# A change to a kernel

A Trainium2 kernel in raw Bass. Each change is traced through the code before it is run; then its result is given, and at the end why.

## The inputs

From the reference program:

~~~python
kernel_name = 'mk_recurrent_d2_jaxref_r8_f5a789'
~~~

The reference program's inputs, by name, type and shape:

~~~text
L0_attn_hidden_states: float32 [8, 1024, 128]
L0_attn_in_proj_w: float32 [512, 128]
L0_attn_conv_w: float32 [256, 4]
L0_attn_conv_b: float32 [256]
L0_attn_x_proj_w: float32 [96, 256]
L0_attn_dt_proj_w: float32 [256, 64]
L0_attn_dt_proj_b: float32 [256]
L0_attn_A_log: float32 [256, 16]
L0_attn_D: float32 [256]
L0_attn_out_proj_w: float32 [128, 256]
L0_ffn_expert_sel: float32 [16, 128]
L0_ffn_keys: float32 [16, 128, 32]
L0_ffn_values: float32 [16, 32, 128]
L0_ffn_route_scale: float32 [1]
L1_attn_W_left: float32 [256, 128]
L1_attn_conv_w: float32 [256, 1, 4]
L1_attn_conv_b: float32 [256]
L1_attn_W_delta: float32 [256, 256]
L1_attn_b_delta: float32 [256]
L1_attn_W_B: float32 [16, 256]
L1_attn_W_C: float32 [16, 256]
L1_attn_A_log: float32 [16]
L1_attn_W_right: float32 [256, 128]
L1_attn_ln_g: float32 [256]
L1_attn_ln_b: float32 [256]
L1_attn_W_out: float32 [128, 256]
L1_ffn_gate_w: float32 [8, 128]
L1_ffn_gate_b: float32 [8]
L1_ffn_expert_bias: float32 [8]
L1_ffn_w1: float32 [8, 128, 512]
L1_ffn_b1: float32 [8, 512]
L1_ffn_w2: float32 [8, 512, 128]
L1_ffn_b2: float32 [8, 128]
~~~

## The kernel

This version passes the check below. Parts that the changes do not touch are left out, as marked.

~~~python
from contextlib import ExitStack
import concourse.bass as bass
from concourse import mybir
ALU = mybir.AluOpType
ACT = mybir.ActivationFunctionType
AX = mybir.AxisListType
F32 = mybir.dt.float32
I32 = mybir.dt.int32
BF16 = mybir.dt.bfloat16
EXP_LN = "natural_log_exp_and_others"
P = 128
SEQS, LEN, DM = 8, 1024, 128
CH = 2
HALF = LEN // 2
TILES = LEN // P
NS = 16
UNITS = 2 * NS
TAPS = 4
RANK = 64
E0, K0, EH = 16, 4, 32
E1, FF = 8, 512
FB = FF // P
BLOCKS = LEN // P + E1 - 1
LAG = 2
AHEAD = 3
SENTINEL = 3.0e38
EPS = 1e-5
KAPPA = 0.807
GAMMA = 0.5 / KAPPA
LN_ERROR = 7e-8
def at_least(eng, sem, value):
    if isinstance(value, int) and value <= 0:
        return
    eng.wait_ge(sem, value)
def build(nc, T, out):
    ctx = ExitStack()
    with ctx:
        def sb(name, shape, dt=F32):
            return ctx.enter_context(nc.sbuf_tensor(name, shape, dt))
        def pb(name, n=512):
            return ctx.enter_context(nc.psum_tensor(name, [P, n], F32))
        def sem(name):
            return ctx.enter_context(nc.semaphore(name))
        x1_dram = T["x1"]
        ident = sb("ident", [P, P])
# ... lines 46 to 53 left out
        A = [sb(f"A{l}", [P, CH, NS]) for l in range(2)]
# ... lines 55 to 71 left out
        before = sb("before", [P, P], BF16)
# ... lines 73 to 89 left out
        xl = [sb(f"xl{q}", [P, CH, LEN]) for q in range(2)]
# ... lines 91 to 94 left out
        proj_rows = sb("proj_rows", [RANK + 2 * NS, LEN])
        parts = [sb(f"parts{q}", [96, LEN], BF16) for q in range(2)]
        rest = u[0:2 * NS, 0, :]
        mid = sb("mid", [2 * NS, LEN], BF16)
# ... lines 99 to 113 left out
        marks = sb("marks", [P, BLOCKS, E1])
        ones_e = sb("ones_e", [P, E1])
        zeros = block_y[0]
        blocks_of = sb("blocks_of", [P, E1])
        block_end = sb("block_end", [P, E1])
        first_slot = sb("first_slot", [P, E1])
        place = sb("place", [P, TILES, E1])
        place_sum = sb("place_sum", [P, TILES])
        expert_f = sb("expert_f", [P, BLOCKS])
        slot_of = [sb(f"slot_of{j}", [P, TILES], I32) for j in range(2)]
        block_expert = [sb(f"block_expert{j}", [P, BLOCKS], I32) for j in range(2)]
        decay = [sb(f"decay{j}", [P, LEN]) for j in range(4)]
        hs = [sb(f"hs{j}", [P, LEN]) for j in range(2)]
        c_sb = [sb(f"c_sb{j}", [P, LEN]) for j in range(4)]
        weighted = [sb(f"weighted{j}", [P, LEN]) for j in range(4)]
        c_dram = [nc.dram_tensor(f"c_rows{q}", (NS, LEN), F32, kind="Internal").ap() for q in range(2)]
        sp_a = [x_tok[:, :, :].rearrange("p a b -> p (a b)"), xn[:, :, :].rearrange("p a b -> p (a b)")]
        sp_e = [sb("sp_e", [P, LEN])[:, :], sum_tok[:, :, :].rearrange("p a b -> p (a b)")]
        sp_t = sb("sp_t", [P, LEN])[:, :]
        tap_rows = [weighted[l][:, :].rearrange("p (c t d) -> p c t d", c=CH, t=TAPS) for l in range(2)]
        ones_rows = hs[0][:, 0:P]
        shift_col = hs[0][:, P:P + CH * P].rearrange("p (c d) -> p c d", c=CH)
        out_mean = sb("out_mean", [P, TILES])
        out_squares = sb("out_squares", [P, TILES])
        out_r = sb("out_r", [P, TILES])
        b_ps = [pb(f"b_ps{j}", LEN) for j in range(2)]
        y_ps = pb("y_ps", LEN)
        side_ps = [pb(f"side_ps{j}") for j in range(2)]
        loaded, first_loaded = sem("loaded"), sem("first_loaded")
# ... lines 143 to 160 left out
        weighted_ready = sem("weighted_ready")
        summed = sem("summed")
# ... lines 163 to 171 left out
        silu_ready = sem("silu_ready")
        mid_ready, mid_copied = sem("mid_ready"), sem("mid_copied")
        lo_ready = sem("lo_ready")
        rows_ready = sem("rows_ready")
        abs_exp, low_ln, high_ln = sem("abs_exp"), sem("low_ln"), sem("high_ln")
        shifted, low_ready, log_ready, dt_ready = sem("shifted"), sem("low_ready"), sem("log_ready"), sem("dt_ready")
        u_ready, u_rest = sem("u_ready"), sem("u_rest")
        back_step1, back_done = sem("back_step1"), sem("back_done")
        back_act = sem("back_act")
        FRONT = [
            [(0, "tr0", 0), (0, "tr1", 1), (1, "x00", 0), (2, "x01", 1), (5, "logits", 0), (7, "x10", 0), (9, "x11", 0),
             (10, "z0", 1), (10, "z1", 0), (11, "z2", 1), (11, "z3", 0), (15, "proj0", 0), (17, "proj1", 0),
             (19, "dt00", 0), (21, "dt01", 0), (23, "dt10", 0), (25, "dt11", 0)],
            [(0, "tr0", 1), (1, "tr1", 1), (2, "logits", 1), (4, "x00", 1), (6, "x01", 1), (7, "ranks", 1), (9, "x10", 1),
             (11, "x11", 1), (12, "z0", 1), (14, "z1", 1), (16, "dt00", 1), (17, "z2", 1), (18, "z3", 1), (19, "dt01", 1),
             (20, "proj0", 1), (22, "proj1", 1), (23, "dt10", 1), (25, "dt11", 1)],
        ]
        BACK = [
            [(3, "yT0", 0), (3, "yT1", 1), (4, "yT2", 0), (4, "yT3", 1), (6, "out0", 1), (8, "out1", 1)],
            [(3, "yT0", 1), (5, "yT2", 1), (8, "yT1", 1), (10, "yT3", 1), (13, "out0", 1), (15, "out1", 1)],
        ]
        AT = [{n: k for k, n, _ in FRONT[f] + BACK[f]} for f in range(2)]
        AFTER_B = [{13, 15, 17, 19, 21, 23, 25}, {3, 8, 14, 16}]
        BLOCKS_AFTER_B = {14, 20, 21}
        FIRST_LOGITS, FFN_AT = 11, (12, 2)
        FFN = [(FFN_AT[0] + 2 * j, f"score{j}", 0) for j in range(TILES)] \
            + [(FFN_AT[0] + 2 * j + 1, f"turn{j}", 1) for j in range(TILES)] \
            + [(FFN_AT[0] + 2 * j + 2, f"values{j}", 1) for j in range(TILES)]
        BLOCK = []
        for i in range(BLOCKS + 1):
            BLOCK += [(2 * i, f"YT{i}", 0)] + ([(2 * i + 1, f"H{i}", 0)] if i < BLOCKS else [])
        def plan(like):
            return 0 if layer_at(like + 1) == 0 else 1
        def layer_at(seq):
            return None if seq < 0 or seq >= 2 * SEQS else int(seq >= SEQS)
        def uses(like):
            b, f = layer_at(like - 1), layer_at(like + 1)
            F = [] if f is None else list(FRONT[f])
            if like == -1:
                F = [v for v in F if v[1] != "logits"] + [(FIRST_LOGITS, n, j) for k, n, j in F if n == "logits"]
            U = [(k, 0, n, j) for k, n, j in (BLOCK if layer_at(like) == 1 else [])] \
                + [(k, 1, n, j) for k, n, j in (BACK[plan(like)] if b is not None else [])] + [(k, 2, n, j) for k, n, j in F] \
                + [(k, 3 if n[:4] == "scor" else 4, n, j) for k, n, j in (FFN if f == 0 else [])]
            return [(n, j) for k, _, n, j in sorted(U, key=lambda v: (v[0], v[1]))]
        BANKS = {like: [[n for n, b in uses(like) if b == j] for j in range(2)] for like in range(-1, 2 * SEQS + 1)}
        BEFORE = {like: [sum(len(BANKS[m][j]) for m in range(-1, like)) for j in range(2)] for like in BANKS}
        def use(B, name):
            g, like = B
            j = [j for j in range(2) if name in BANKS[like][j]][0]
            n = BEFORE[like][j] + BANKS[like][j].index(name) + 1
            return j, n + (0 if isinstance(g, int) else (g - like) * len(BANKS[like][j]))
        def fill(pe, B, name):
            j, count = use(B, name)
            at_least(pe, free[j], count - 1)
            return side_ps[j], full[j]
        def taken(eng, B, name):
            j, count = use(B, name)
            eng.wait_ge(free[j], count)
        def take(eng, B, name):
            j, count = use(B, name)
            eng.wait_ge(full[j], count)
            return side_ps[j], free[j]
        def wait_apart(dve, sem, value):
            dve.wait_ge(sem, value)
            dve.tensor_copy(idle[:, 1:2], idle[:, 0:1])
        block = ctx.enter_context(nc.Block())
        N_LOADS = 0
# ... lines 239 to 246 left out
        N_LOADS = 16 * (len(plain) + len(spreads) + 1)
# ... lines 248 to 250 left out
        def rows(ap, s):
            return ap.rearrange("(s j p) d -> s p j d", s=SEQS, p=P)[bass.ds(s, 1)].rearrange("a p j d -> p (a j) d")
        LAST_BACK = 24
        def sp_load_x(sp, layer, s, g):
            at_least(sp, log_ready, CH * (g - 1) + 1)
            sp.dma_start(x_tok[:, :, :], rows(x_src[layer], s)).then_inc(x_in, 16)
        def sp_back(sp, like, layer, s, g, k):
            if k == 1:
                sp.wait_ge(stored, 16 * (g + 2))
                sp.dma_start(x_back[:, :, :], rows(x_src[layer], s)).then_inc(x_back_in, 16)
            if k == S_ADD[plan(like)] + 1:
                sp.wait_ge(back_done, g + 1)
                sp.dma_start(rows(x_dst[layer], s), x_back[:, :, :]).then_inc(stored, 16)
        PER_BODY = [(BLOCKS + 1) // 2, BLOCKS // 2]
        def block_count(s, i):
            return PER_BODY[i % 2] * s + i // 2 + 1
        def sp_load_block(sp, B, s, par, i):
            j = i % 2
            if i == 0:
                sp.wait_ge(scattered, 16 * TILES * (s + 1))
            sp.dma_start(block_x[j][:, :], T[f"sorted_x{par}"][i * P:(i + 1) * P, :]).then_inc(block_in[j], 16)
            e = sp.value_load(block_expert[par][0:1, i:i + 1], min_val=0, max_val=E1 - 1)
            sp.dma_start(expert[j][:, :], T["experts"][bass.ds(e, 1)].rearrange("a p n -> p (a n)"))\
                .then_inc(expert_in[j], 16)
        def sp_blocks(sp, B, s, par, k):
            i = k // 2
            if k % 2 == 0 and 1 <= i <= BLOCKS:
                taken(sp, B, f"YT{i}")
                sp.dma_start(T[f"sorted_y{par}"][(i - 1) * P:i * P, :], block_y[(i - 1) % 2][:, :])\
                    .then_inc(block_out[(i - 1) % 2], 16)
            if k % 2 == 0 and i + 1 < BLOCKS:
                sp_load_block(sp, B, s, par, i + 1)
# ... lines 283 to 326 left out
        S_SCATTER, B_GATHER = 9, 1
        def pool_waits(pool, front, back, k):
            if front is not None and k == S_SCATTER:
                s = front
                pool.wait_ge(experts_ready, s + 1)
                pool.wait_ge(zeroed, 16 * 2 * (BLOCKS - 1))
                for j in range(2):
                    at_least(pool, block_in[j], 16 * PER_BODY[j] * (s - 1))
            if back is not None and k == B_GATHER:
                for j in range(2):
                    pool.wait_ge(block_out[j], 16 * PER_BODY[j] * (back + 1))
        def pool_indirect(pool, front, back, par, k):
            if front is not None and S_SCATTER <= k < S_SCATTER + TILES // 2:
                for n in range(2):
                    j = 2 * (k - S_SCATTER) + n
                    pool.indirect_dma_start(T[f"sorted_x{par}"], bass.IndirectOffsetOnAxis(slot_of[par][:, j:j + 1], 0),
                                            xn[:, j, :], None).then_inc(scattered, 16)
            if back is not None and B_GATHER <= k < B_GATHER + TILES // 2:
                for n in range(2):
                    j = 2 * (k - B_GATHER) + n
                    pool.indirect_dma_start(g_tok[par][:, j, :], None, T[f"sorted_y{par}"],
                                            bass.IndirectOffsetOnAxis(slot_of[par][:, j:j + 1], 0)).then_inc(gathered, 16)
        E_LOAD, E_MEAN, E_RSTD, E_SHIFT, E_NORM = 25, 27, 28, 29, (30, 31)
        S_GATE, S_SILU_X = (6, 2), (12, 12)
        S_SILU_Z, S_MUL, S_ADD = (12, 19), 21, (9, 22)
        S_REST, S_SP, S_U = (24, 23), ((22, 26), (21, 26)), (26, 25)
        def sp_front(sp, B, layer, s, g, q, k):
            if k == AT[layer]["proj1"] + 2:
                r = RANK if layer == 0 else 0
                sp.wait_ge(rows_ready, 2 * g + 2)
                sp.dma_start(c_dram[q], proj_rows[r + NS:r + 2 * NS, :]).then_inc(c_stored, 16)
            if layer == 1 and k == UNITS - 1:
                sp_load_block(sp, B, s, q, 0)
        def at(layer, k, names):
            return [n for n in names if AT[layer][n] == k]
        def logits_step(B, layer):
            return FIRST_LOGITS if B[1] == -1 else AT[layer]["logits"]
        def pe_logits(pe, B, layer, k):
            if k == logits_step(B, layer):
                if B[1] == -1:
                    pe.wait_ge(loaded, N_LOADS)
                bank, done = fill(pe, B, "logits")
                v, n = ((sel_w, E0), (gate_w, E1))[layer]
                for j in range(TILES):
                    mm = pe.matmul(bank[:, n * j:n * j + n], xnT[:, TAPS + j * P:TAPS + (j + 1) * P], v[:, :], start=True, stop=True)
                mm.then_inc(done, 1)
        def pe_front(pe, B, layer, s, g, q, k):
# ... lines 374 to 415 left out
            for name in at(layer, k, ("proj0", "proj1")):
                t = int(name[4])
                pe.wait_ge(silu_ready, g + 1)
                v, n = ((x_w, RANK + 2 * NS), (bc_w, 2 * NS))[layer]
                bank, done = fill(pe, B, name)
# ... lines 421 to 424 left out
            for name in at(layer, k, ("dt00", "dt01", "dt10", "dt11")):
# ... lines 426 to 431 left out
                else:
                    pe.wait_ge(silu_ready, g + 1)
                    for i in range(CH):
                        mm = pe.matmul(bank[:, :], delta_w[:, i, c * P:(c + 1) * P],
                                       xl[q][:, i, t * HALF:(t + 1) * HALF], start=(i == 0), stop=(i == CH - 1))
                mm.then_inc(done, 1)
        def pe_score(pe, B, k):
            j, off = divmod(k - FFN_AT[0], FFN_AT[1])
            if off == 0 and 0 <= j < TILES:
                bank, done = fill(pe, B, f"score{j}")
                pe.matmul(bank[:, :], xnT[:, TAPS + j * P:TAPS + (j + 1) * P], keys[:, :], start=True, stop=True).then_inc(done, 1)
        def pe_turn(pe, B, k):
            j, off = divmod(k - 1 - FFN_AT[0], FFN_AT[1])
# ... lines 445 to 483 left out
        def pool_norm(pool, g, k):
            if k == E_SHIFT:
                pool.wait_ge(rstd_ready, 2 * g + 2)
                at_least(pool, xn_ready, 2 * g)
                pool.tensor_tensor(nmr[:, :], minus_mean[:, :], rstd[:, :], ALU.mult).then_inc(nmr_ready, 1)
        def act_front(act, B, layer, s, g, q, k):
            for name in at(layer, k, ("tr0", "tr1")):
                n = int(name[2])
                bank, done = take(act, B, name)
                act.activation(xnT[:, TAPS + n * HALF:TAPS + (n + 1) * HALF], bank[:, :], ACT.Copy).then_inc(done, 1)
            for name in at(layer, k, ("x00", "x01", "x10", "x11")):
                c, t = int(name[1]), int(name[2])
                bank, done = take(act, B, name)
                act.activation(xl[q][:, c, t * HALF:(t + 1) * HALF], bank[:, :], ACT.Identity,
                               bias=conv_b[layer][:, c:c + 1]).then_inc(done, 1)
            for name in at(layer, k, ("z0", "z1", "z2", "z3")):
                b = int(name[1])
                bank, done = take(act, B, name)
                act.activation(zs[q][:, 2 * b:2 * b + 2, :], bank[:, :].rearrange("p (j d) -> p j d", j=2), ACT.Copy)\
                    .then_inc(done, 1)
            if layer == 0 and k == logits_step(B, 0):
                bank, done = take(act, B, "logits")
                act.activation(probs[:, :, 0:E0], bank[:, 0:TILES * E0].rearrange("p (j e) -> p j e", e=E0),
                               ACT.Exp, scale=-1.0).then_inc(done, 1)
            if k == S_REST[layer] + 1:
                act.wait_ge(rest_ready, g + 1)
                act.activation(mid[:, :], rest, ACT.Copy).then_inc(mid_ready, 1)
                act.wait_ge(mid_ready, g + 1)
                act.activation(parts[q][2 * NS:4 * NS, :], mid[:, :], ACT.Copy).then_inc(mid_copied, 1)
            for name in at(layer, k, ("dt00", "dt01", "dt10", "dt11")):
                c, t = int(name[2]), int(name[3])
                if c == t == 0 and layer_at(B[1] - 1) is not None:
                    taken(act, B, "out1")
                if c == 1 and t == 0 and layer == 1:
                    act.wait_ge(scattered, 16 * TILES * (s + 1))
                cols = slice(t * HALF, (t + 1) * HALF)
                bank, done = take(act, B, name)
                act.activation(sp_a[c][:, cols], bank[:, :], ACT.Abs, bias=dt_bs[layer][:, c:c + 1], scale=1 / GAMMA)
                act.activation(dt[q][:, c, cols], bank[:, :], ACT.Relu, bias=dt_b[layer][:, c:c + 1]).then_inc(done, 1)
            for c in range(CH):
                n = CH * g + c + 1
                if k == S_SP[layer][c] + 2:
                    act.wait_ge(shifted, n)
                    act.activation(sp_a[c], sp_t, ACT.Exp, scale=-GAMMA).then_inc(low_ready, 1)
                if k == S_SP[layer][c]:
                    if c == 1:
                        at_least(act, back_done, B[0])
                    taken(act, B, f"dt{c}1")
                    act.activation(sp_e[c], sp_a[c], ACT.Exp, scale=-GAMMA).then_inc(abs_exp, 1)
                    act.wait_ge(abs_exp, n)
                    act.activation(sp_t, sp_e[c], ACT.Ln, bias=1.0, scale=KAPPA).then_inc(low_ln, 1)
                    act.activation(sp_e[c], sp_e[c], ACT.Ln, bias=1.0).then_inc(high_ln, 1)
            for name in at(layer, k, ("proj0", "proj1")):
                t = int(name[4])
                r = RANK if layer == 0 else 0
                if t == 0:
                    at_least(act, c_stored, 16 * g)
                    at_least(act, b_ready, UNITS * (g - 1))
                cols = slice(t * HALF, (t + 1) * HALF)
                bank, done = take(act, B, name)
                act.activation(proj_rows[0:r + 2 * NS, cols], bank[0:r + 2 * NS, :], ACT.Copy).then_inc(rows_ready, 1)
                act.activation(parts[q][0:2 * NS, cols], bank[r:r + 2 * NS, :], ACT.Copy).then_inc(done, 1)
        def act_silu(act, g, like, k):
            f = plan(like)
            x, z = k == S_SILU_X[f] and like + 1 < 2 * SEQS, k == S_SILU_Z[f]
            if not x and not z:
                return
            B, q, layer = (g, like), (like + 1) % 2, layer_at(like + 1)
            if x:
                taken(act, B, "x11")
                for c in range(CH):
                    i = act.activation(xl[q][:, c, :], xl[q][:, c, :], ACT.Silu)
                i.then_inc(silu_ready, 1)
            if z and layer is not None:
                for name in (("z2", "z3"), ("z3",))[layer]:
                    taken(act, B, name)
                for n in range(2):
                    act.activation(zs[q][:, 4 * n:4 * n + 4, :], zs[q][:, 4 * n:4 * n + 4, :], ACT.Silu)
            if z and layer_at(like) == 0:
                taken(act, (g - 1, like - 1) if like != 1 else (g - 1, 1), "values7")
                act.activation(g_tok[like % 2][:, :, :], g_tok[like % 2][:, :, :], ACT.Silu).then_inc(g_ready, 1)
            if z and layer_at(like - 1) == 1:
                act.wait_ge(gathered, 16 * TILES * (g - SEQS))
                act.activation(g_tok[(like - 1) % 2][:, :, :], g_tok[(like - 1) % 2][:, :, :], ACT.Silu).then_inc(g_ready, 1)
            nc.scalar.preload_act_table_set(EXP_LN)
        def act_turn(act, B, s, q, k):
            j, off = divmod(k - 1 - FFN_AT[0], FFN_AT[1])
            if off == 0 and 0 <= j < TILES:
                bank, done = take(act, B, f"turn{j}")
                if j >= 2:
                    taken(act, B, f"values{j - 2}")
                act.activation(scoredT[j % 2], bank[:, :], ACT.Copy).then_inc(done, 1)
            j, off = divmod(k - 2 - FFN_AT[0], FFN_AT[1])
            if off == 0 and 0 <= j < TILES:
                bank, done = take(act, B, f"values{j}")
                if j == 0:
                    at_least(act, back_done, s - 1)
                act.activation(g_tok[q][:, j, :], bank[:, 0:DM], ACT.Copy).then_inc(done, 1)
        def gate_step(B, layer):
            return FIRST_LOGITS if B[1] == -1 else S_GATE[layer]
        def dve_score(dve, B, s, k):
            j, off = divmod(k - FFN_AT[0], FFN_AT[1])
            if off == 0 and 0 <= j < TILES:
                if j == 0:
                    dve.wait_ge(gate_step0, 9 * s + 9)
                bank, done = take(dve, B, f"score{j}")
                if j >= 2:
                    take(dve, B, f"turn{j - 2}")
                dve.scalar_tensor_tensor(scored[j % 2].rearrange("p (e h) -> p e h", h=EH),
                                         bank[:, :].rearrange("p (e h) -> p e h", h=EH), 0.0,
                                         share[:, j, :].unsqueeze(2).to_broadcast([P, E0, EH]),
                                         ALU.max, ALU.mult).then_inc(done, 1)
        def dve_front(dve, B, layer, s, g, q, k):
            if layer == 0 and k == gate_step(B, 0):
                n = 9 * s
                taken(dve, B, "logits")
                dve.tensor_scalar(replaced[:, :, 0:E0], probs[:, :, 0:E0], 1.0, None, ALU.add).then_inc(gate_step0, 1)
                dve.wait_ge(gate_step0, n + 1)
                dve.reciprocal(probs[:, :, 0:E0], replaced[:, :, 0:E0]).then_inc(gate_step0, 1)
# ... lines 603 to 608 left out
            if layer == 0 and k == gate_step(B, 0) + 1:
# ... lines 610 to 616 left out
                dve.scalar_tensor_tensor(share[:, :, :], replaced[:, :, 0:E0], 0.0, probs[:, :, 0:E0], ALU.is_lt,
                                         ALU.mult).then_inc(gate_step0, 1)
                dve.wait_ge(gate_step0, n + 6)
                dve.tensor_reduce(share_sum[:, :], share[:, :, :], AX.X, ALU.add).then_inc(gate_step0, 1)
                dve.wait_ge(gate_step0, n + 7)
                dve.tensor_scalar(share_sum[:, :], share_sum[:, :], 1e-9, None, ALU.max).then_inc(gate_extra, 1)
                dve.wait_ge(gate_extra, 2 * s + 1)
                dve.reciprocal(share_sum[:, :], share_sum[:, :]).then_inc(gate_step0, 1)
                dve.wait_ge(gate_step0, n + 8)
                dve.tensor_scalar(share_sum[:, :], share_sum[:, :], route[:, 0:1], None, ALU.mult).then_inc(gate_extra, 1)
                dve.wait_ge(gate_extra, 2 * s + 2)
                dve.tensor_tensor(share[:, :, :], share[:, :, :],
                                  share_sum[:, :].unsqueeze(2).to_broadcast([P, TILES, E0]), ALU.mult).then_inc(gate_step0, 1)
            if layer == 1 and k == S_GATE[1]:
                n = 5 * s
                bank, done = take(dve, B, "logits")
                logits = probs[:, :, E1:2 * E1]
                dve.tensor_tensor(logits, bank[:, 0:TILES * E1].rearrange("p (j e) -> p j e", e=E1),
                                  gate_b[:, :].unsqueeze(1).to_broadcast([P, TILES, E1]), ALU.add).then_inc(done, 1)
                taken(dve, B, "logits")
                dve.tensor_tensor(logits, logits,
                                  expert_bias[:, :].unsqueeze(1).to_broadcast([P, TILES, E1]), ALU.add).then_inc(gate_step1, 1)
                wait_apart(dve, gate_step1, n + 1)
                for j in range(TILES):
# ... lines 641 to 653 left out
            if layer == 1 and k == AT[1]["ranks"]:
# ... lines 655 to 658 left out
                dve.wait_ge(slot_step, n + 1)
                dve.tensor_reduce(blocks_of[:, :], marks[:, 0:E1, :], AX.X, ALU.add).then_inc(slot_step, 1)
                dve.wait_ge(slot_step, n + 2)
                dve.tensor_tensor_scan(block_end[:, :], ones_e[:, :], blocks_of[:, :], 0.0, ALU.mult,
                                       ALU.add).then_inc(slot_step, 1)
                dve.wait_ge(slot_step, n + 3)
                dve.tensor_tensor(first_slot[:, :], block_end[:, :], blocks_of[:, :], ALU.subtract).then_inc(slot_step, 1)
                bank, done = take(dve, B, "ranks")
                dve.wait_ge(slot_step, n + 4)
                dve.scalar_tensor_tensor(place[:, :, :], first_slot[:, :].unsqueeze(1).to_broadcast([P, TILES, E1]), float(P),
                                         bank[:, 0:TILES * E1].rearrange("p (j e) -> p j e", e=E1), ALU.mult,
                                         ALU.add).then_inc(done, 1)
                taken(dve, B, "ranks")
                dve.tensor_tensor(place[:, :, :], place[:, :, :], onehot[:, :, :], ALU.mult).then_inc(place_step, 1)
                dve.wait_ge(place_step, 2 * s + 1)
                dve.tensor_reduce(place_sum[:, :], place[:, :, :], AX.X, ALU.add).then_inc(place_step, 1)
                dve.wait_ge(place_step, 2 * s + 2)
                at_least(dve, gathered, 16 * TILES * (s - 1))
                dve.tensor_copy(slot_of[q][:, :], place_sum[:, :]).then_inc(slots_ready, 1)
            if layer == 1 and k == AT[1]["ranks"] + 1:
                n = 3 * s
                dve.tensor_tensor(marks[:, :, :], block_end[:, :].unsqueeze(1).to_broadcast([P, BLOCKS, E1]),
                                  tile_numbers[:, :, :], ALU.is_le).then_inc(expert_step, 1)
                dve.wait_ge(expert_step, 2 * s + 1)
                dve.tensor_reduce(expert_f[:, :], marks[:, :, :], AX.X, ALU.add).then_inc(expert_step, 1)
                dve.wait_ge(expert_step, 2 * s + 2)
                for j in range(2):
                    at_least(dve, expert_in[j], 16 * PER_BODY[j] * (s - 1))
                dve.tensor_scalar(block_expert[q][:, :], expert_f[:, :], float(E1 - 1), None, ALU.min)\
                    .then_inc(experts_ready, 1)
            if k == S_REST[layer]:
                r = RANK if layer == 0 else 0
                for t in range(2):
                    taken(dve, B, f"proj{t}")
                dve.tensor_tensor(rest, proj_rows[r:r + 2 * NS, :], parts[q][0:2 * NS, :], ALU.subtract)\
                    .then_inc(rest_ready, 1)
            if k == S_REST[layer] + 2:
                dve.wait_ge(mid_ready, g + 1)
                dve.wait_ge(rest_ready, g + 1)
                dve.tensor_tensor(parts[q][4 * NS:6 * NS, :], rest, mid[:, :], ALU.subtract).then_inc(lo_ready, 1)
            for c in range(CH):
                if k == S_SP[layer][c] + 2:
                    dve.wait_ge(high_ln, CH * g + c + 1)
                    dve.wait_ge(low_ready, CH * g + c + 1)
                    dve.scalar_tensor_tensor(sp_e[c], sp_e[c], -LN_ERROR, sp_a[c], ALU.add, ALU.max).then_inc(log_ready, 1)
                if layer == 1 and k == S_SP[layer][c] + 4:
                    dve.wait_ge(dt_ready, CH * g + c + 1)
                    dve.tensor_scalar(dt[q][:, c, :], dt[q][:, c, :], 1e-4, 10.0, ALU.max, ALU.min).then_inc(clipped, 1)
            if k == S_U[layer]:
                if layer == 1:
                    dve.wait_ge(clipped, CH * s + 1)
                else:
                    dve.wait_ge(dt_ready, CH * g + 1)
                dve.wait_ge(silu_ready, g + 1)
                dve.wait_ge(mid_ready, g + 1)
                dve.wait_ge(lo_ready, g + 1)
                dve.tensor_tensor(u[:, 0, :], dt[q][:, 0, :], xl[q][:, 0, :], ALU.mult).then_inc(u_ready, 1)
        rest_ready = sem("rest_ready")
        gate_extra = sem("gate_extra")
        clipped = sem("clipped")
        def unit(g, k, lag):
            if k - lag >= UNITS:
                return g + 1, k - lag - UNITS
            return (g, k - lag) if k >= lag else (g - 1, k - lag + UNITS)
        def none(g, k):
            return isinstance(g, int) and (g < 0 or g >= 2 * SEQS)
        def count(g, k):
            return g * UNITS + (k + 1)
        def c_count(g, k):
            return 16 * (g * (UNITS // 4) + k // 4 + 1)
        def sp_core(sp, g, k, p, like):
            gc, kc = unit(g, k, -AHEAD)
            if not none(gc, kc) and not (like == -1 and k < UNITS - AHEAD):
                if kc == 0:
                    sp.wait_ge(c_stored, 16 * (gc + 1))
                at_least(sp, weighted_ready, count(gc, kc) - 4)
                side = p if kc >= AHEAD else 1 - p
                n = kc % NS
                sp.dma_start(c_sb[kc % 4][:, :], c_dram[side][n:n + 1, :].to_broadcast([P, LEN])).then_inc(c_in[kc % 4], 16)
        def pe_b(pe, g, k, p):
            gb, kb = unit(g, k, -1)
            if not none(gb, kb):
                side = p if kb else 1 - p
                n = kb % NS
                if kb == 0:
                    pe.wait_ge(mid_copied, gb + 1)
                    pe.wait_ge(lo_ready, gb + 1)
                at_least(pe, scanned, count(gb, kb) - 2)
                for t in range(2):
                    cols = slice(t * HALF, (t + 1) * HALF)
                    mm = pe.matmul(b_ps[kb % 2][:, cols], spread[:, n, :], parts[side][:, cols], start=True, stop=True)
                mm.then_inc(b_ready, 1)
        def pe_y(pe, g, k, p, like):
            gr, kr = unit(g, k, LAG)
            if not none(gr, kr):
                c, n = divmod(kr, NS)
                layer = layer_at(like if k >= LAG else like - 1)
                own = p if k >= LAG else 1 - p
                if n == 0:
                    at_least(pe, y_taken, gr * 2 + c)
                    for j in range(TILES if layer == 0 else 0):
                        cols = slice(j * P, (j + 1) * P)
                        pe.matmul(y_ps[:, cols], xl[own][:, c, cols], diag_d[:, c, :], start=(j % 4 == 0), stop=False,
                                  skip_group_check=True)
                pe.wait_ge(weighted_ready, count(gr, kr))
                for j in range(TILES):
                    cols = slice(j * P, (j + 1) * P)
                    mm = pe.matmul(y_ps[:, cols], weighted[kr % 4][:, cols], ident[:, :], is_transpose=True,
                                   start=(layer == 1 and n == 0 and j % 4 == 0), stop=(n == NS - 1), skip_group_check=True)
                mm.then_inc(summed, 1)
        def act_core(act, g, k, p, like):
            ga, ka = unit(g, k, -AHEAD)
            if not none(ga, ka) and not (like == -1 and k < UNITS - AHEAD):
                own = ka >= AHEAD
                layer = layer_at(like if own else like + 1)
                c, n = divmod(ka, NS)
                at_least(act, scanned, count(ga, ka) - 4)
                if n == 0:
                    if layer == 1:
                        act.wait_ge(clipped, CH * (ga - SEQS) + c + 1)
                    else:
                        act.wait_ge(dt_ready, CH * ga + c + 1)
                act.activation(decay[ka % 4][:, :], dt[p if own else 1 - p][:, c, :], ACT.Exp,
                               scale=A[layer][:, c, n:n + 1]).then_inc(decay_ready, 1)
        POOL_BEHIND = (0, 1, 2, 4, 5, 6, 7, 12, 13, 14, 15, 23, 26, 28, 30)
        def dve_inject(dve, g, k):
            if none(g, k):
                return
            c, n = divmod(k, NS)
            if k == 0:
                dve.wait_ge(u_ready, g + 1)
            if k == NS:
                dve.wait_ge(u_rest, g + 1)
            dve.wait_ge(decay_ready, count(g, k))
            if k not in POOL_BEHIND:
                at_least(dve, weighted_ready, count(g, k) - 2)
            dve.wait_ge(b_ready, count(g, k))
            dve.tensor_tensor(b_ps[k % 2][:, :], u[:, c, :], b_ps[k % 2][:, :], ALU.mult).then_inc(inject_ready, 1)
        def dve_scan(dve, g, k):
            if none(g, k):
                return
            if k in POOL_BEHIND:
                at_least(dve, weighted_ready, count(g, k) - 2)
            dve.wait_ge(inject_ready, count(g, k))
            dve.tensor_tensor_scan(hs[k % 2][:, :], decay[k % 4][:, :], b_ps[k % 2][:, :], 0.0, ALU.mult, ALU.add)\
                .then_inc(scanned, 1)
        def pool_core(pool, g, k):
            pool.wait_ge(scanned, count(g, k))
            pool.wait_ge(c_in[k % 4], c_count(g, k))
            at_least(pool, summed, count(g, k) - 4)
            pool.tensor_tensor(weighted[k % 4][:, :], hs[k % 2][:, :], c_sb[k % 4][:, :], ALU.mult)\
                .then_inc(weighted_ready, 1)
        def pool_u(pool, g, p, layer):
            if layer == 1:
                pool.wait_ge(clipped, CH * (g - SEQS) + CH)
            else:
                pool.wait_ge(dt_ready, CH * g + CH)
            at_least(pool, scanned, count(g, -1))
            pool.tensor_tensor(u[:, 1, :], dt[p][:, 1, :], xl[p][:, 1, :], ALU.mult).then_inc(u_rest, 1)
        def pool_front(pool, layer, g, q, k):
            for c in range(CH):
                if k == S_SP[layer][c] + 1:
                    pool.wait_ge(low_ln, CH * g + c + 1)
                    pool.tensor_tensor(sp_t, sp_t, sp_a[c], ALU.add).then_inc(shifted, 1)
                if k == S_SP[layer][c] + 3:
                    pool.wait_ge(log_ready, CH * g + c + 1)
                    pool.tensor_tensor(dt[q][:, c, :], dt[q][:, c, :], sp_e[c], ALU.add).then_inc(dt_ready, 1)
        def dve_take_y(dve, g, c, p):
            dve.wait_ge(summed, count(g, c * NS + NS - 1))
            d = slice(c * P, (c + 1) * P)
            dve.tensor_tensor(zs[p][:, :, d], zs[p][:, :, d], y_ps[:, :].rearrange("p (j d) -> p j d", d=P), ALU.mult)\
                .then_inc(y_taken, 1)
        def pe_back(pe, B, layer, g, p, k):
# ... lines 832 to 850 left out
        def dve_back(dve, B, layer, s, g, p, k):
            f = plan(B[1])
            for name in at(f, k, ("out0", "out1")) if layer == 0 else []:
                n = int(name[3])
                if n == 0:
                    dve.wait_ge(g_ready, g + 1)
                    if layer_at(B[1]) is not None:
                        dve.wait_ge(dt_ready, CH * (g + 2))
                tiles = slice(4 * n, 4 * n + 4)
                bank, done = take(dve, B, f"out{n}")
                dve.tensor_tensor(sum_tok[:, tiles, :], bank[:, :].rearrange("p (j d) -> p j d", d=DM),
                                  g_tok[p][:, tiles, :], ALU.mult).then_inc(done, 1)
            for name in at(f, k, ("out0", "out1")) if layer == 1 else []:
                n = int(name[3])
                if n == 0:
                    dve.wait_ge(back_act, 2 * s + 2)
                    if layer_at(B[1]) is not None:
                        dve.wait_ge(dt_ready, CH * (g + 2))
                bank, done = take(dve, B, f"out{n}")
                for j in range(4):
# ... lines 871 to 874 left out
            if layer == 1 and k == S_MUL:
                taken(dve, B, "out0")
                taken(dve, B, "out1")
                dve.wait_ge(g_ready, g + 1)
                dve.tensor_tensor(sum_tok[:, :, :], sum_tok[:, :, :], g_tok[p][:, :, :], ALU.mult).then_inc(back_step1, 1)
        def pool_back(pool, B, layer, s, g, k):
            if k == S_ADD[plan(B[1])]:
                if layer == 0:
                    taken(pool, B, "out0")
                    taken(pool, B, "out1")
                else:
                    pool.wait_ge(back_step1, s + 1)
                pool.wait_ge(x_back_in, 16 * (g + 1))
                pool.tensor_tensor(x_back[:, :, :], x_back[:, :, :], sum_tok[:, :, :], ALU.add).then_inc(back_done, 1)
        def act_back(act, B, layer, s, g, p, k):
            for name in at(plan(B[1]), k, ("yT0", "yT1", "yT2", "yT3")):
                c, t = divmod(int(name[2]), 2)
                bank, done = take(act, B, name)
                act.activation(dt[p][:, c, t * HALF:(t + 1) * HALF], bank[:, :], ACT.Copy).then_inc(done, 1)
            if layer == 1 and k in (3, 4):
                if k == 3:
# ... lines 896 to 914 left out
        def layer_of(g, static):
            return 0 if static < SEQS else 1
        def over_bodies(eng, body):
            body(-1, -1)
            body(0, 0)
            for layer in range(2):
                first = SEQS * layer + 1
                with eng.Fori(0, 2) as i:
                    for m in range(2):
                        body(first + m + 2 * i, first + m)
                for like in range(first + 4, first + 8):
                    body(like, like)
        def local(g, like):
            return (0, g) if like < SEQS else (1, g - SEQS)
# ... lines 929 to 940 left out
            def zero_padding():
                sp.wait_ge(prep, PREP_CONV)
                for j in range(2):
                    for i in range(BLOCKS):
                        sp.dma_start(T[f"sorted_x{j}"][i * P:(i + 1) * P, :], zeros[:, :])\
                            .then_inc(zeroed if i else stored, 16)
# ... lines 947 to 966 left out
            def spread_taps(l):
                for c in range(CH):
                    mm = pe.matmul(b_ps[0][:, c * 512:(c + 1) * 512], ones_rows[:, :],
                                   tap_rows[l][:, c, :, :].rearrange("p t d -> p (t d)"), start=True, stop=True)
                mm.then_inc(prep_pe, 1)
            def column_sums(n, rhs_cols):
                for c in range(CH):
                    mm = pe.matmul(b_ps[1][:, n * HALF:n * HALF + DM], rhs_cols[c], out_w[1][:, c, :], start=(c == 0), stop=(c == CH - 1))
                mm.then_inc(prep_pe, 1)
            def pe_prepare(pe, k):
                if k == 12:
                    pe.wait_ge(prep, PREP_PLAIN)
                    spread_taps(1)
                    column_sums(0, [shift_col[:, c, :] for c in range(CH)])
                if k == 14:
                    pe.wait_ge(prep, PREP_GAIN)
                    column_sums(1, [ones_rows[:, :], ones_rows[:, :]])
                if k == UNITS - 2:
                    pe.wait_ge(prep, PREP_ALL)
# ... lines 986 to 988 left out
            def pe_side(pe, g, like, k):
                if like >= 1:
                    pe_back(pe, (g, like), layer_at(like - 1), g - 1, (like - 1) % 2, k)
                if like + 1 < 2 * SEQS:
                    layer, s = local(g + 1, like + 1)
                    pe_front(pe, (g, like), layer, s, g + 1, (like + 1) % 2, k)
# ... lines 995 to 1017 left out
        def _(act):
# ... lines 1019 to 1023 left out
            def act_prepare(act):
                act.activation(A[0][:, :, :], A[0][:, :, :], ACT.Exp).then_inc(prep_act, 1)
                act.activation(small[:, 0, 0:NS], A[1][:, 0, :], ACT.Abs).then_inc(prep_act, 1)
                act.wait_ge(prep_act, 2)
                act.activation(small[:, 1, 0:NS], small[:, 0, 0:NS], ACT.Exp, scale=-1.0).then_inc(prep_act, 1)
                act.wait_ge(prep_act, 3)
                act.activation(small[:, 3, 0:NS], small[:, 1, 0:NS], ACT.Copy, bias=1.0).then_inc(prep_act, 1)
                act.wait_ge(prep_act, 4)
                act.activation(small[:, 2, 0:NS], small[:, 3, 0:NS], ACT.Ln).then_inc(prep_act, 1)
# ... lines 1033 to 1062 left out
            def link(i):
                step[0] += 1
                i.then_inc(prep, 1)
                dve.wait_ge(prep, step[0])
            def taps_of(l):
                for c in range(CH):
                    link(dve.tensor_tensor(tap_rows[l][:, c, :, :], ident[:, :].unsqueeze(1).to_broadcast([P, TAPS, P]),
                                           conv_w[l][:, c, :].unsqueeze(2).to_broadcast([P, TAPS, P]), ALU.mult))
            def weights_of(l):
                w = in_w if l == 0 else side_w
                for c in range(CH):
                    link(dve.tensor_tensor(conv_mm[l][:, c, :, :], b_ps[0][:, c * 512:(c + 1) * 512].rearrange("p (t d) -> p t d", d=P),
                                           w[:, c * P:(c + 1) * P].unsqueeze(1).to_broadcast([P, TAPS, P]), ALU.mult))
# ... lines 1076 to 1124 left out
            def body(g, like):
                for k in range(UNITS):
                    dve_inject(dve, g, k)
                    if k >= 1:
                        dve_side(dve, g, like, k - 1)
                    if like == 2 * SEQS and k > LAST_BACK:
                        return
                    dve_scan(dve, g, k)
                dve_side(dve, g, like, UNITS - 1)
# ... lines 1134 to 1150 left out
        def _(pool):
            pool_norm(pool, 0, E_SHIFT)
            def body(g, like):
                for k in range(UNITS):
                    front = g + 1 - SEQS if layer_at(like + 1) == 1 else None
                    back = g - 1 - SEQS if layer_at(like - 1) == 1 else None
                    pool_waits(pool, front, back, k)
                    if 0 <= like < 2 * SEQS:
                        pool_core(pool, g, k)
                    if layer_at(like - 1) is not None:
                        layer, s = local(g - 1, like - 1)
                        pool_back(pool, (g, like), layer, s, g - 1, k)
                    if 0 <= like < 2 * SEQS and k == 1:
                        pool_u(pool, g, like % 2, layer_at(like))
                    if like + 1 < 2 * SEQS:
                        layer, s = local(g + 1, like + 1)
                        pool_front(pool, layer, g + 1, (like + 1) % 2, k)
                    if like + 2 < 2 * SEQS:
                        pool_norm(pool, g + 2, k)
                    pool_indirect(pool, front, back, (like + 1) % 2, k)
            over_bodies(pool, body)
PREP_TAPS = 2 + CH
PREP_CONV = PREP_TAPS + 5 + CH
PREP_PLAIN = PREP_CONV + 2 + 1 + CH + 1 + CH
PREP_GAIN = PREP_PLAIN + CH + 2 + 4 + CH + CH
PREP_ALL = PREP_GAIN + CH + 1 + CH
def kernel(**inputs):
    import ml_dtypes
    import numpy as np
    import concourse.bacc as bacc
    from concourse.bass_utils import run_bass_kernel_spmd
    w = {k: np.asarray(v) for k, v in inputs.items()}
    def halves(a):
        return a.reshape((CH, P) + a.shape[1:]).swapaxes(0, 1)
    data = {
        "x": w["L0_attn_hidden_states"].reshape(SEQS * LEN, DM),
        "ident": np.eye(P, dtype=np.float32),
        "part_rows": np.tile(np.eye(2 * NS, dtype=np.float32), (3, 1)),
# ... lines 1189 to 1221 left out
        "tile_sizes": np.tile(np.arange(E1, dtype=np.float32) * P, E1),
# ... lines 1223 to 1226 left out
    for name, a in data.items():
        arrays[f"in_{name}"] = np.ascontiguousarray(a)
        T[name] = nc.dram_tensor(f"in_{name}", a.shape, mybir.dt.from_np(a.dtype), kind="ExternalInput").ap()
    T["x1"] = nc.dram_tensor("x1", (SEQS * LEN, DM), F32, kind="Internal").ap()
    for j in range(2):
        T[f"sorted_x{j}"] = nc.dram_tensor(f"sorted_x{j}", (BLOCKS * P, DM), F32, kind="Internal").ap()
        T[f"sorted_y{j}"] = nc.dram_tensor(f"sorted_y{j}", (BLOCKS * P, DM), F32, kind="Internal").ap()
    out = nc.dram_tensor("out_x", (SEQS * LEN, DM), F32, kind="ExternalOutput").ap()
# ... lines 1235 to 1238 left out
~~~

## The check

Each version is built for the chip and then run in the instruction-level simulator with its race detector on. The run must end, and the outputs must be finite and agree with the reference within bounds. A version can fail by a data race, a semaphore race, a deadlock, NaN or inf, wrong values, a read of memory that it has not written, or a refusal by the build. The simulator fills memory that was never written with NaN and refuses most reads of bytes that still belong to an earlier tile.

## Change 1, to the kernel above

~~~diff
--- before.py
+++ after.py
@@ -123,9 +123,9 @@
         slot_of = [sb(f"slot_of{j}", [P, TILES], I32) for j in range(2)]
         block_expert = [sb(f"block_expert{j}", [P, BLOCKS], I32) for j in range(2)]
         decay = [sb(f"decay{j}", [P, LEN]) for j in range(4)]
-        hs = [sb(f"hs{j}", [P, LEN]) for j in range(2)]
+        hs = [sb(f"hs{j}", [P, LEN]) for j in range(3)]
         c_sb = [sb(f"c_sb{j}", [P, LEN]) for j in range(4)]
-        weighted = [sb(f"weighted{j}", [P, LEN]) for j in range(4)]
+        weighted = [sb(f"weighted{j}", [P, LEN]) for j in range(3)]
         c_dram = [nc.dram_tensor(f"c_rows{q}", (NS, LEN), F32, kind="Internal").ap() for q in range(2)]
         sp_a = [x_tok[:, :, :].rearrange("p a b -> p (a b)"), xn[:, :, :].rearrange("p a b -> p (a b)")]
         sp_e = [sb("sp_e", [P, LEN])[:, :], sum_tok[:, :, :].rearrange("p a b -> p (a b)")]
@@ -191,7 +191,7 @@
             [(3, "yT0", 1), (5, "yT2", 1), (8, "yT1", 1), (10, "yT3", 1), (13, "out0", 1), (15, "out1", 1)],
         ]
         AT = [{n: k for k, n, _ in FRONT[f] + BACK[f]} for f in range(2)]
-        AFTER_B = [{13, 15, 17, 19, 21, 23, 25}, {3, 8, 14, 16}]
+        AFTER_B = [{0, 1, 2, 13, 15, 17, 19, 21, 23, 25}, {3, 8, 14, 16}]
         BLOCKS_AFTER_B = {14, 20, 21}
         FIRST_LOGITS, FFN_AT = 11, (12, 2)
         FFN = [(FFN_AT[0] + 2 * j, f"score{j}", 0) for j in range(TILES)] \
@@ -349,7 +349,8 @@
         E_LOAD, E_MEAN, E_RSTD, E_SHIFT, E_NORM = 25, 27, 28, 29, (30, 31)
         S_GATE, S_SILU_X = (6, 2), (12, 12)
         S_SILU_Z, S_MUL, S_ADD = (12, 19), 21, (9, 22)
-        S_REST, S_SP, S_U = (24, 23), ((22, 26), (21, 26)), (26, 25)
+        S_REST, S_SP, S_U = (19, 23), ((22, 26), (21, 26)), (26, 26)
+        MID, LOW = (0, 2 * NS), (2 * NS, 4 * NS)
         def sp_front(sp, B, layer, s, g, q, k):
             if k == AT[layer]["proj1"] + 2:
                 r = RANK if layer == 0 else 0
@@ -509,7 +510,7 @@
                 act.wait_ge(rest_ready, g + 1)
                 act.activation(mid[:, :], rest, ACT.Copy).then_inc(mid_ready, 1)
                 act.wait_ge(mid_ready, g + 1)
-                act.activation(parts[q][2 * NS:4 * NS, :], mid[:, :], ACT.Copy).then_inc(mid_copied, 1)
+                act.activation(parts[q][MID[layer]:MID[layer] + 2 * NS, :], mid[:, :], ACT.Copy).then_inc(mid_copied, 1)
             for name in at(layer, k, ("dt00", "dt01", "dt10", "dt11")):
                 c, t = int(name[2]), int(name[3])
                 if c == t == 0 and layer_at(B[1] - 1) is not None:
@@ -542,7 +543,7 @@
                 cols = slice(t * HALF, (t + 1) * HALF)
                 bank, done = take(act, B, name)
                 act.activation(proj_rows[0:r + 2 * NS, cols], bank[0:r + 2 * NS, :], ACT.Copy).then_inc(rows_ready, 1)
-                act.activation(parts[q][0:2 * NS, cols], bank[r:r + 2 * NS, :], ACT.Copy).then_inc(done, 1)
+                act.activation(parts[q][r:r + 2 * NS, cols], bank[r:r + 2 * NS, :], ACT.Copy).then_inc(done, 1)
         def act_silu(act, g, like, k):
             f = plan(like)
             x, z = k == S_SILU_X[f] and like + 1 < 2 * SEQS, k == S_SILU_Z[f]
@@ -686,16 +687,6 @@
                     at_least(dve, expert_in[j], 16 * PER_BODY[j] * (s - 1))
                 dve.tensor_scalar(block_expert[q][:, :], expert_f[:, :], float(E1 - 1), None, ALU.min)\
                     .then_inc(experts_ready, 1)
-            if k == S_REST[layer]:
-                r = RANK if layer == 0 else 0
-                for t in range(2):
-                    taken(dve, B, f"proj{t}")
-                dve.tensor_tensor(rest, proj_rows[r:r + 2 * NS, :], parts[q][0:2 * NS, :], ALU.subtract)\
-                    .then_inc(rest_ready, 1)
-            if k == S_REST[layer] + 2:
-                dve.wait_ge(mid_ready, g + 1)
-                dve.wait_ge(rest_ready, g + 1)
-                dve.tensor_tensor(parts[q][4 * NS:6 * NS, :], rest, mid[:, :], ALU.subtract).then_inc(lo_ready, 1)
             for c in range(CH):
                 if k == S_SP[layer][c] + 2:
                     dve.wait_ge(high_ln, CH * g + c + 1)
@@ -704,15 +695,6 @@
                 if layer == 1 and k == S_SP[layer][c] + 4:
                     dve.wait_ge(dt_ready, CH * g + c + 1)
                     dve.tensor_scalar(dt[q][:, c, :], dt[q][:, c, :], 1e-4, 10.0, ALU.max, ALU.min).then_inc(clipped, 1)
-            if k == S_U[layer]:
-                if layer == 1:
-                    dve.wait_ge(clipped, CH * s + 1)
-                else:
-                    dve.wait_ge(dt_ready, CH * g + 1)
-                dve.wait_ge(silu_ready, g + 1)
-                dve.wait_ge(mid_ready, g + 1)
-                dve.wait_ge(lo_ready, g + 1)
-                dve.tensor_tensor(u[:, 0, :], dt[q][:, 0, :], xl[q][:, 0, :], ALU.mult).then_inc(u_ready, 1)
         rest_ready = sem("rest_ready")
         gate_extra = sem("gate_extra")
         clipped = sem("clipped")
@@ -724,6 +706,10 @@
             return isinstance(g, int) and (g < 0 or g >= 2 * SEQS)
         def count(g, k):
             return g * UNITS + (k + 1)
+        def third(k):
+            return k % 3 if k < 30 else k - 30
+        def third_used(g, k):
+            return count(g, k) - (2 if k < 2 else 5 if k == 2 else 3)
         def c_count(g, k):
             return 16 * (g * (UNITS // 4) + k // 4 + 1)
         def sp_core(sp, g, k, p, like):
@@ -763,7 +749,7 @@
                 pe.wait_ge(weighted_ready, count(gr, kr))
                 for j in range(TILES):
                     cols = slice(j * P, (j + 1) * P)
-                    mm = pe.matmul(y_ps[:, cols], weighted[kr % 4][:, cols], ident[:, :], is_transpose=True,
+                    mm = pe.matmul(y_ps[:, cols], weighted[third(kr)][:, cols], ident[:, :], is_transpose=True,
                                    start=(layer == 1 and n == 0 and j % 4 == 0), stop=(n == NS - 1), skip_group_check=True)
                 mm.then_inc(summed, 1)
         def act_core(act, g, k, p, like):
@@ -791,22 +777,22 @@
                 dve.wait_ge(u_rest, g + 1)
             dve.wait_ge(decay_ready, count(g, k))
             if k not in POOL_BEHIND:
-                at_least(dve, weighted_ready, count(g, k) - 2)
+                at_least(dve, weighted_ready, third_used(g, k))
             dve.wait_ge(b_ready, count(g, k))
             dve.tensor_tensor(b_ps[k % 2][:, :], u[:, c, :], b_ps[k % 2][:, :], ALU.mult).then_inc(inject_ready, 1)
         def dve_scan(dve, g, k):
             if none(g, k):
                 return
             if k in POOL_BEHIND:
-                at_least(dve, weighted_ready, count(g, k) - 2)
+                at_least(dve, weighted_ready, third_used(g, k))
             dve.wait_ge(inject_ready, count(g, k))
-            dve.tensor_tensor_scan(hs[k % 2][:, :], decay[k % 4][:, :], b_ps[k % 2][:, :], 0.0, ALU.mult, ALU.add)\
+            dve.tensor_tensor_scan(hs[third(k)][:, :], decay[k % 4][:, :], b_ps[k % 2][:, :], 0.0, ALU.mult, ALU.add)\
                 .then_inc(scanned, 1)
         def pool_core(pool, g, k):
             pool.wait_ge(scanned, count(g, k))
             pool.wait_ge(c_in[k % 4], c_count(g, k))
-            at_least(pool, summed, count(g, k) - 4)
-            pool.tensor_tensor(weighted[k % 4][:, :], hs[k % 2][:, :], c_sb[k % 4][:, :], ALU.mult)\
+            at_least(pool, summed, third_used(g, k))
+            pool.tensor_tensor(weighted[third(k)][:, :], hs[third(k)][:, :], c_sb[k % 4][:, :], ALU.mult)\
                 .then_inc(weighted_ready, 1)
         def pool_u(pool, g, p, layer):
             if layer == 1:
@@ -815,6 +801,27 @@
                 pool.wait_ge(dt_ready, CH * g + CH)
             at_least(pool, scanned, count(g, -1))
             pool.tensor_tensor(u[:, 1, :], dt[p][:, 1, :], xl[p][:, 1, :], ALU.mult).then_inc(u_rest, 1)
+        def pool_split(pool, B, layer, g, q, k):
+            if k in (S_REST[layer], S_REST[layer] + 2) and B[1] >= 0:
+                pool.wait_ge(weighted_ready, count(B[0], k))
+            if k == S_REST[layer]:
+                r = RANK if layer == 0 else 0
+                for t in range(2):
+                    taken(pool, B, f"proj{t}")
+                pool.tensor_tensor(rest, proj_rows[r:r + 2 * NS, :], parts[q][r:r + 2 * NS, :], ALU.subtract)\
+                    .then_inc(rest_ready, 1)
+                pool.wait_ge(rest_ready, g + 1)
+            if k == S_REST[layer] + 2:
+                pool.wait_ge(mid_ready, g + 1)
+                pool.tensor_tensor(parts[q][LOW[layer]:LOW[layer] + 2 * NS, :], rest, mid[:, :], ALU.subtract).then_inc(lo_ready, 1)
+                pool.wait_ge(lo_ready, g + 1)
+            if k == S_U[layer]:
+                if layer == 1:
+                    pool.wait_ge(clipped, CH * (g - SEQS) + 1)
+                else:
+                    pool.wait_ge(dt_ready, CH * g + 1)
+                pool.wait_ge(silu_ready, g + 1)
+                pool.tensor_tensor(u[:, 0, :], dt[q][:, 0, :], xl[q][:, 0, :], ALU.mult).then_inc(u_ready, 1)
         def pool_front(pool, layer, g, q, k):
             for c in range(CH):
                 if k == S_SP[layer][c] + 1:
@@ -1165,6 +1172,7 @@
                     if like + 1 < 2 * SEQS:
                         layer, s = local(g + 1, like + 1)
                         pool_front(pool, layer, g + 1, (like + 1) % 2, k)
+                        pool_split(pool, (g, like), layer, g + 1, (like + 1) % 2, k)
                     if like + 2 < 2 * SEQS:
                         pool_norm(pool, g + 2, k)
                     pool_indirect(pool, front, back, (like + 1) % 2, k)
~~~

### Trace

1. The hunks, in order.
- `hs` goes from 2 to 3 tiles, `weighted` from 4 to 3.
- `AFTER_B[0]` gains 0, 1, 2 (order of PE side work).
- `S_REST[0]` goes from 24 to 19, `S_U[1]` from 25 to 26; `MID`, `LOW` are new.
- ACT writes mid to `parts[q][MID[layer]...]` and the high part to `parts[q][r:r+32]`.
- Three blocks leave `dve_front`: rest, low part, `u[:, 0, :]`.
- `third`, `third_used` are new; they index `hs` and `weighted` and set the waits on `weighted_ready` and `summed`.
- `pool_split` takes over the removed blocks, called after `pool_front`.

2. Space: one [P, 1024] fp32 tile is added and one removed, so SBUF is level. `ones_rows`, `shift_col` use `hs[0]` and `tap_rows` uses `weighted[0]`, `weighted[1]`; all still exist.

3. Does the slot rotation match its wait? Slots: k=0,1,2 give 0,1,2; k=27,28,29 give 0,1,2; k=30,31 give 0,1. With count(g,k)=32g+k+1:
- k=0: 32g+1-2 = 32g-1 = count(g-1,30), last user of slot 0.
- k=1: 32g = count(g-1,31), slot 1.
- k=2: 32g+3-5 = 32g-2 = count(g-1,29), slot 2.
- k=3: minus 3 is count(g,0). k=30: count(g,27), slot 0. k=31: count(g,28), slot 1.
At g=0 the values for k=0,1,2 are -1, 0, -2 and `at_least` skips them; k=3 gives 1. Each trip waits for exactly the previous owner. PE, DVE and Pool all index through `third`, so no reader is left on the old modulo.

4. Can the tighter `summed` wait close a cycle? Pool (g,0) needs summed(g-1,30), done by PE at step 0 of body g after weighted(g-1,30). Pool (g,1) needs summed(g-1,31), PE step 1; the `pe_b` there needs scanned(g,0), and that scan needs weighted(g-1,30). Both come earlier. Pool 19 needs summed(16), at PE step 18, where `pe_y` waits for `y_taken`. That needs summed(15) and a DVE side step; inject 18 in front of it needs only weighted(15), and pool 15 needs summed(12). No cycle. The step that calls `dve_take_y` is in `dve_side`, left out.

5. Does `AFTER_B` with 0, 1, 2 stall PE? The using line is left out. `pe_b` at step 0 needs scanned(g-1,31), at step 1 scanned(g,0), at step 2 scanned(g,1). Those scans need b(g,0) from step 31 and b(g,1) from step 0, decays from earlier ACT steps, and older weighted products. The side uses at these steps are tr0, tr1, x00, x01, none of which a printed DVE line consumes. No loop appears; bank order comes from `BANKS`, which does not depend on `AFTER_B`.

6. Are the three parts still consistent? Layer 0 has r=64: high 64:96, mid `MID[0]`=0:32, low `LOW[0]`=32:64. Layer 1: high 0:32, mid 32:64, low 64:96. All 96 rows are written once each per layer. `part_rows` is the 32-row identity tiled three times, so the spread sums rows n, n+32, n+64 whatever the order. The values survive the permutation.

7. Are the Pool operands legal? `proj_rows[r:r+32]` and `parts[q][r:r+32]` start on the same partition, 64 or 0; `rest` and `mid` both start at 0. All are in SBUF; Pool touches no PSUM. Outputs start at other partitions (64 to 0, 0 to 32 or 64). The Trainium skill's GPSIMD Engine Reference says core k serves its own 16 partitions and a consecutive Pool instruction reading another core's output needs a semaphore wait. It does not say how a shifted output is treated. The added `pool.wait_ge(rest_ready, g + 1)`, `wait_ge(lo_ready, g + 1)` and `wait_ge(weighted_ready, count(B[0], k))` provide completion waits around each shifted instruction.

8. Does the earlier `rest` write hit a live `u[:, 0, :]`? Injects 0..15 read it. At k=19 in body g, `pool_core` has already waited scanned(g,19), beyond inject 15. At k=23 likewise. In body -1 no inject exists. The sources: `taken(... proj0/proj1)` fires after ACT's parts copy, whose in-order predecessor wrote `proj_rows`. Closed.

9. Mid and low. ACT at k=20 (24) waits `rest_ready` g+1. Pool raises it only after waiting for the previous `lo_ready`, so the old read of `mid` is over. Pool at k=21 (25) waits `mid_ready` and has waited `rest_ready` itself. The low rows of `parts[q]` were last read by PE for g-2; ACT's proj0 waits b_ready ≥ 32(g-1), and `taken` carries that to Pool. `pe_b` waits `mid_copied` and `lo_ready`; the high rows precede `mid_copied` on ACT. `proj_rows` is rewritten by ACT only after it has met the previous `rest_ready` for mid.

10. Final `u`. At k=26 Pool waits dt_ready 2g+1 (it raised it at k=25) or clipped, raised by DVE side 25 in trip 26 before scan 26. For g=8 the clipped value is 1, correct for the first. `silu_ready` is waited. The reads of rest are over: ACT's by `mid_ready`, Pool's own by `lo_ready`. DVE's first inject waits `u_ready` g+1, Pool's only increments. The next rest write follows scans that needed that `u_ready`.

11. What did DVE lose? Waits on proj, `silu_ready`, `mid_ready`, `lo_ready` served the moved instructions' operands. `dve_take_y` reads Silu'd `zs`; later `decay_ready` waits follow those ACTIVATEs on ACT's FIFO, so that order remains. ACT rewrites `xl[q]` two bodies on, after scans that required `u_ready`.

12. Can the new Pool waits deadlock? Pool 19 needs ACT step 17, hence PE step 17, hence bank 0 freed after score2 by DVE side 16. That side runs before scan 17, which Pool has passed. Pool 21 needs ACT step 20, which needs `rest_ready` from Pool 19 and scans up to 19. ACT's turn and values work at 20 needs PE steps behind weighted(17). No circle. In layer 1, Pool 23 needs ACT 22, Pool 25 needs ACT 24.

13. Weighing: every traced reuse closes. The riskiest new access is Pool's write of `rest` over `u` at k=19, closed by `pool.wait_ge(scanned, count(g, k))`. Remaining doubt lies with the shifted Pool outputs and the left-out PE ordering. The forecast is a pass.

Verdict before the run: it passes the check (chance of passing: 82 in 100).

### Result

The version passed the check.

## Why change 1 passed

A near version failed with a data race:

~~~text
RaceCondition: Serialization hazard (Pool instruction with Q7 core 4 reading SBUF partitions 64-79 then Pool instruction with Q7 core 0 reading SBUF partitions 64-79): the earlier instruction is Pool instruction #35 and engine Pool is only synchronized with Pool instructions through #32 when the current instruction issues; two Q7 cores both reading, or both writing, the same 16 SBUF partitions at the same time can corrupt data and hang the Pool engine (seen on trn2 hardware). Make the Pool engine wait for the earlier instruction's completion before it issues the current one.
Earlier instruction:
[cut]
~~~

From that version to this one:

~~~diff
--- before.py
+++ after.py
@@ -803,4 +803,6 @@
             pool.tensor_tensor(u[:, 1, :], dt[p][:, 1, :], xl[p][:, 1, :], ALU.mult).then_inc(u_rest, 1)
         def pool_split(pool, B, layer, g, q, k):
+            if k in (S_REST[layer], S_REST[layer] + 2) and B[1] >= 0:
+                pool.wait_ge(weighted_ready, count(B[0], k))
             if k == S_REST[layer]:
                 r = RANK if layer == 0 else 0
~~~

The weak point is the Pool split of layer 0 at `k == S_REST[layer]`, step 19. `pool_core` has just issued a product over 128 partitions, in which core 4 reads partitions 64-79. The split then reads `proj_rows[r:r + 2 * NS, :]` and `parts[q][r:r + 2 * NS, :]` with r = 64. Cores are counted from the operand's start, so core 0 now reads 64-79. The deciding rule is in the message: two cores may not both read, or both write, the same 16 partitions at once, and Pool issue order does not prevent it.

`pool.wait_ge(weighted_ready, count(B[0], k))` closes this, because the product itself raises `weighted_ready` to that count on completion. The near version differs only by this line and its `if`, and its message names cores 4 and 0 on 64-79. The pair is likely the step-19 product and the `rest` subtraction.

The same line covers the low part. In layer 0 at step 21 core 0 writes from partition 32, where the product's core 2 writes; that case was not run alone. After the split, the waits on `rest_ready` and `lo_ready` hold back later Pool work. In body -1 no product precedes. The earlier `nmr` product is likely ordered through the data leading to `proj0` and `proj1`, partly in left-out lines.

On a chip. No chip run of this version is shown, and a pass in the simulator leaves that open.

The trace in hindsight. The forecast was right, but the core risk was only half reached. Step 7 decided it: it lists the three added waits, yet asks about outputs and a consecutive instruction reading another core's output. The message concerns two cores reading the same partitions. Step 13 names the write of `rest` over `u` as riskiest, while the near run broke on the core overlap.

Step 12 is false in "ACT's turn and values work at 20": for turn, 20 - 1 - 12 = 7 leaves off = 1, so only values3 falls there. The conclusion holds.

The slot counts of step 3 recount correctly. Steps 4 and 5 leaned on left-out PE and DVE lines. The result settles their deadlock doubt and the shifted-output doubt for the simulator.

To carry over. When work moves to Pool with an operand starting at another partition than its neighbour's, count the Q7 cores from each operand's start. Check that Pool waits for the neighbour's completion wherever different cores read, or write, the same 16 partitions.
